# A change to a kernel

A Trainium2 kernel in raw Bass for eight cores. Each change is traced through the code before it is run; then its result is given, and at the end why.

## The inputs

From the reference program:

~~~python
kernel_name = 'mk_seq_postln_d1_jaxref_1024_da2124'
def setup_inputs(seed: int = 0):
    np.random.seed(seed)
    _w = jnp.asarray
    def _L0_attn_setup():
        import jax, jax.numpy as jnp
        import numpy as np
        B, T = (4, 2048)
        D_MODEL = 1024
        N_HEADS = 8
        HEAD_DIM = 256
        KV_LRANK = 64
        def _orthogonalize_per_head(w):
            chunks = w.reshape(N_HEADS, HEAD_DIM, D_MODEL)
            def ns(m):
                A = m @ m.T
                Bm = 1.5 * jnp.eye(HEAD_DIM, dtype=m.dtype) - 0.5 * A
                return Bm @ m
            return jax.vmap(ns)(chunks).reshape(w.shape)
        key = jax.random.key(seed)
        ks = jax.random.split(key, 6)
        def lin(k, out_dim, in_dim):
            bound = 1.0 / np.sqrt(in_dim)
            return jax.random.uniform(k, (out_dim, in_dim), jnp.float32, -bound, bound)
        Wq = _orthogonalize_per_head(lin(ks[0], N_HEADS * HEAD_DIM, D_MODEL))
        return {'x': jax.random.normal(ks[1], (B, T, D_MODEL), jnp.float32), 'Wq': Wq, 'Wkv_down': lin(ks[2], KV_LRANK, D_MODEL), 'Wk_up': lin(ks[3], N_HEADS * HEAD_DIM, KV_LRANK), 'Wv_up': lin(ks[4], N_HEADS * HEAD_DIM, KV_LRANK), 'Wo': lin(ks[5], D_MODEL, N_HEADS * HEAD_DIM)}
    _L0_attn_in = _L0_attn_setup()
    def _L0_ffn_setup():
        import jax, jax.numpy as jnp
        import numpy as np
        NUM_EXPERTS = 8
        EXPERT_CAPACITY = 2.0
        DIM = 1024
        HIDDEN_DIM = 4096
        key = jax.random.key(seed)
        k_x, k_g, k_w1, k_w2 = jax.random.split(key, 4)
        n, t, d, f, e = (8, 1024, DIM, HIDDEN_DIM, NUM_EXPERTS)
        x = jax.random.normal(k_x, (n, t, d), dtype=jnp.float32)
        gate_w = jax.random.normal(k_g, (e, d), dtype=jnp.float32) * 0.02
        w1 = jax.random.normal(k_w1, (e, d, f), dtype=jnp.float32) * 0.02
        w2 = jax.random.normal(k_w2, (e, f, d), dtype=jnp.float32) * 0.02
        return {'x': x, 'gate_w': gate_w, 'w1': w1, 'w2': w2}
    _L0_ffn_in = _L0_ffn_setup()
    _d = {
        "L0_attn_x": _L0_attn_in["x"],
        "L0_attn_Wq": _L0_attn_in["Wq"],
        "L0_attn_Wkv_down": _L0_attn_in["Wkv_down"],
        "L0_attn_Wk_up": _L0_attn_in["Wk_up"],
        "L0_attn_Wv_up": _L0_attn_in["Wv_up"],
        "L0_attn_Wo": _L0_attn_in["Wo"],
        "L0_ffn_gate_w": _L0_ffn_in["gate_w"],
        "L0_ffn_w1": _L0_ffn_in["w1"],
        "L0_ffn_w2": _L0_ffn_in["w2"],
    }
    _x0 = _d["L0_attn_x"]
    _d["L0_attn_x"] = jax.random.normal(jax.random.fold_in(jax.random.key(seed), 1), (16, 2048, 1024), dtype=_x0.dtype)
    del _x0
    return _d
~~~

## The kernel

This version passes the check below. Parts that the changes do not touch are left out, as marked.

~~~python
from contextlib import ExitStack
import numpy as np
import concourse.bass as bass
import concourse.mybir as mybir
from concourse.bass_utils import run_bass_kernel_spmd
from concourse.bass import IndirectOffsetOnAxis
F32 = mybir.dt.float32
BF16 = mybir.dt.bfloat16
U32 = mybir.dt.uint32
AF = mybir.ActivationFunctionType
ALU = mybir.AluOpType
AX = mybir.AxisListType
NB = 2
T = 2048
D = 1024
H = 8
HD = 256
LR = 64
FF = 4096
NE = 8
KS = 512
NBE = NB * NE
NIT = NE * NB
RPB = 32
NRAD = 15
EPS = 1e-5
BASE = 16512
KB = 1024
def pro_jobs(b):
    jobs = [("a", c, 0) for c in range(8)] if b == 0 else []
    jobs += [("lt", qc, 0) for qc in range(4)]
    jobs += [("nt", g, 0) for g in range(4)]
    jobs += [("q", p, qc) for qc in range(4) for p in range(4)]
    return jobs
def by_act(job):
    return 1 if job[0] in ("lt", "q") or (job[0] == "a" and job[1] % 2 == 0) else 0
def by_dve(job):
    return 1 if job[0] in ("nt", "q") or (job[0] == "a" and job[1] % 2 == 1) else 0
def act_upto(b, n):
    return sum(by_act(j) for bb in range(b) for j in pro_jobs(bb)) + sum(by_act(j) for j in pro_jobs(b)[:n + 1])
def dve_upto(b, n):
    return sum(by_dve(j) for bb in range(b) for j in pro_jobs(bb)) + sum(by_dve(j) for j in pro_jobs(b)[:n + 1])
def jobs_upto(b, n):
    return sum(len(pro_jobs(bb)) for bb in range(b)) + n + 1
def step_slot(b, s):
    return b * 9 * RPB + (0 if s == -2 else 8 + 9 * (s + 1))
def red_slot(b, s, j):
    return step_slot(b, s) + (j if s == -2 or j < 2 else j + 1)
def turn_slot(b, s):
    return step_slot(b, s) + (2 if s + 2 < RPB else 0)
def build():
    nc = bass.Bass("TRN2", target_bir_lowering=False)
    st = ExitStack()
    x_d = nc.dram_tensor("x", [NB, T, D], F32, kind="ExternalInput").ap()
    xT_d = nc.dram_tensor("xT", [NB, D, T], F32, kind="ExternalInput").ap()
    wq_d = nc.dram_tensor("wq", [H * HD, D], F32, kind="ExternalInput").ap()
    wkvT_d = nc.dram_tensor("wkvT", [D, LR], F32, kind="ExternalInput").ap()
    wk_d = nc.dram_tensor("wk", [H * HD, LR], F32, kind="ExternalInput").ap()
    wvp_d = nc.dram_tensor("wvp", [H * HD, 2 * LR], F32, kind="ExternalInput").ap()
    woT_d = nc.dram_tensor("woT", [H * HD, D], F32, kind="ExternalInput").ap()
    gwT_d = nc.dram_tensor("gwT", [D, NE], F32, kind="ExternalInput").ap()
    w1_d = nc.dram_tensor("w1", [NE, D, FF], F32, kind="ExternalInput").ap()
    w2_d = nc.dram_tensor("w2", [NE, FF, D], F32, kind="ExternalInput").ap()
    cst_d = nc.dram_tensor("cst", [128, 384], F32, kind="ExternalInput").ap()
    pt_d = nc.dram_tensor("pt", [128, 16, 2], F32, kind="ExternalInput").ap()
    dig_d = nc.dram_tensor("dig", [128, NRAD, 3], U32, kind="ExternalInput").ap()
    out_d = nc.dram_tensor("out", [NB, T, D], F32, kind="ExternalOutput").ap()
    xg_d = [nc.dram_tensor(f"xg{b}", [T, D], BF16, kind="Internal").ap() for b in range(NB)]
    ffna_d = [nc.dram_tensor(f"ffna{b}", [T, D], F32, kind="Internal").ap() for b in range(NB)]
    def sem(name):
        return st.enter_context(nc.semaphore(name))
    s_pj, s_p1, s_s, s_pv, s_wj, s_z = sem("s_pj"), sem("s_p1"), sem("s_s"), sem("s_pv"), sem("s_wj"), sem("s_z")
    s_ct, s_px, s_ij, s_xt, s_h, s_y = sem("s_ct"), sem("s_px"), sem("s_ij"), sem("s_xt"), sem("s_h"), sem("s_y")
    s_own, s_init, s_pjv, s_lz, s_p1v = sem("s_own"), sem("s_init"), sem("s_pjv"), sem("s_lz"), sem("s_p1v")
    s_neg, s_nrm, s_wjv, s_zd, s_var = sem("s_neg"), sem("s_nrm"), sem("s_wjv"), sem("s_zd"), sem("s_var")
    s_lg, s_par, s_eq, s_sel = sem("s_lg"), sem("s_par"), sem("s_eq"), sem("s_sel")
    s_bm, s_ix, s_xe, s_ys, s_l2v = (sem("s_bm"), sem("s_ix"), sem("s_xe"), sem("s_ys"), sem("s_l2v"))
    s_pja, s_exp, s_ln, s_rs, s_wja = sem("s_pja"), sem("s_exp"), sem("s_ln"), sem("s_rs"), sem("s_wja")
    s_sq, s_x1, s_gex, s_ge, s_l2a = sem("s_sq"), sem("s_x1"), sem("s_gex"), sem("s_ge"), sem("s_l2a")
    s_own_a = sem("s_own_a")
    s_qz = sem("s_qz")
    s_cst, s_sm, s_wq, s_wo, s_tab = sem("s_cst"), sem("s_sm"), sem("s_wq"), sem("s_wo"), sem("s_tab")
    s_xT = [sem(f"s_xT{b}") for b in range(NB)]
    s_mr = [sem(f"s_mr{i}") for i in range(2)]
    s_xl = [sem(f"s_xl{i}") for i in range(2)]
    s_x1f = [sem(f"s_x1f{i}") for i in range(2)]
    s_x1g = [sem(f"s_x1g{i}") for i in range(2)]
    s_w1 = [sem(f"s_w1_{p}") for p in range(4)]
    s_w2 = [sem(f"s_w2_{p}") for p in range(2)]
    s_gx = [sem(f"s_gx{a}") for a in range(4)]
    s_sc = [sem(f"s_sc{i}") for i in range(2)]
    s_l2 = [sem(f"s_l2_{i}") for i in range(8)]
    s_out = [sem(f"s_out{i}") for i in range(8)]
    def at(name, shape, dtype, off):
        return nc.alloc_sbuf_tensor_at(name, shape, dtype, offset=off).ap()
    R1 = BASE
    R2 = R1 + 48 * KB
    R3 = R2 + 32 * KB
    R4 = R3 + 32 * KB
    R5 = R4 + 16 * KB
    R6 = R5 + 32 * KB
# ... lines 102 to 105 left out
    xn_sb = at("xn", [128, 4, D], BF16, R6)
    xinT_sb = at("xinT", [128, 8, 512], BF16, R6 + 8 * KB)
    y_sb = at("y", [128, 4, D], F32, R6 + 16 * KB)
    l2a_sb = at("l2a", [128, 2, D], F32, R6)
    l2b_sb = at("l2b", [128, 8, D], F32, R1)
    wo_sb = at("wo", [128, 16, D], BF16, R1)
    xT_sb = at("xTs", [128, 8, T], BF16, R2)
    q_sb = at("qs", [128, H, T], BF16, R3)
# ... lines 114 to 117 left out
    wk_sb = at("wks", [128, 16, LR], BF16, R4 + 14 * KB)
    E_sb = at("E", [128, 8, 512], BF16, R5)
    oT_sb = at("oT", [128, 4, T], BF16, R5 + 8 * KB)
    zt_sb = at("zt", [128, 2, D], F32, R5 + 24 * KB)
    woT_sb = at("woTs", [128, 8, 512], BF16, R5 + 24 * KB)
    xt_sb = at("xt", [128, 2, D], F32, R6)
    rS_sb = at("rS", [128, 2, 512], F32, R6 + 4 * KB)
    junk_sb = at("junk", [128, D], BF16, R6 + 8 * KB)
    A_sb = at("A", [128, 8, 512], BF16, R6 + 10 * KB)
    wg_sb = at("wg", [128, 4, 1032], BF16, R6 + 18 * KB)
    wv_sb = at("wvs", [128, 16, 128], BF16, R6 + 18 * KB + 8256)
    wkg_sb = at("wkg", [128, 8, 72], BF16, R6 + 22 * KB + 8256)
    cand_sb = at("cand", [128, NBE, 3], U32, R5)
    cmp_sb = at("cmp", [128, NBE, 3, 16], BF16, R5 + 256)
    bsel_sb = at("bsel", [128, 2, NBE, 4], F32, R5 + 1792)
    part_sb = at("part", [128, 2, 48], BF16, R5 + 2304)
    gt_sb = at("gt", [128, NBE, 16], BF16, R5 + 2560)
    eq_sb = at("eq", [128, NBE, 16], BF16, R5 + 3072)
    inc_sb = at("inc", [128, 256], F32, R5 + 3584)
    exc_sb = at("exc", [128, 256], BF16, R5 + 4608)
    need_sb = at("need", [128, NBE], F32, R5 + 5120)
    pos_sb = at("pos", [128, 256], F32, R5 + 5184)
    tmp_sb = at("tmp", [128, 256], F32, R5 + 6208)
    tm2_sb = at("tm2", [128, 256], F32, R5 + 7232)
    pex_sb = at("pex", [128, 32, NE], F32, R5 + 8256)
    gsel_sb = at("gsel", [128, NBE, 16], BF16, R5 + 9280)
    res_sb = at("res", [128, 256], F32, R5 + 9792)
    dig_sb = at("digs", [128, NRAD, 3], U32, R5 + 10816)
    smk_sb = at("smk", [128, NBE, 16], F32, R5 + 11008)
    off = [R7]
    def keep(name, shape, dtype, size):
        o = off[0]
        off[0] += (size + 31) // 32 * 32
        return at(name, shape, dtype, o)
# ... lines 152 to 169 left out
    mean_sb = keep("mean", [128, 32], F32, 128)
    rstd_sb = keep("rstd", [128, 32], F32, 128)
    nmr_sb = keep("nmr", [128, 32], F32, 128)
# ... lines 173 to 181 left out
    ps_t = st.enter_context(nc.psum_tensor("ps", [128, 4096], F32))
    ps = [ps_t[:, q * 512:(q + 1) * 512] for q in range(8)]
    pw = [ps_t[:, 1024:2048], ps_t[:, 2048:3072]]
    psb = [ps[q].bitcast(BF16) for q in range(8)]
    def half(h):
        return slice(0, 64) if h % 2 == 0 else slice(64, 128)
    def other(h):
        return slice(64, 128) if h % 2 == 0 else slice(0, 64)
    with nc.Block() as blk:
# ... lines 191 to 233 left out
                def pv(n):
                    g, kp = n // 16, n % 16
                    h = g % H
                    if kp == 0 and g >= 2:
                        t.wait_ge(s_nrm, g - 1)
                    t.wait_ge(s_exp, n + 1)
                    t.matmul(ps[6 + g % 2], lv_sb[:, kp, 64:192] if h % 2 == 0 else lv_sb[:, kp, 0:128],
                             E_sb[:, n % 8, :], start=(kp == 0), stop=(kp == 15)).then_inc(s_pv, 1)
# ... lines 242 to 333 left out
            def slot_list(it):
                t.wait_ge(s_bm, it + 1)
                t.wait_ge(s_ix, it)
                for tp in range(16):
                    mm = t.matmul(ps[7][:, 0:20], B_sb[:, tp, :], R_sb[:, tp, :, :].rearrange("p a v -> p (a v)"),
                                  start=(tp == 0), stop=(tp == 15))
                mm.then_inc(s_ij, 1)
            def turn_rows(it, a):
                n = it * 4 + a
                t.wait_ge(s_gx[a], (it + 1) * 16)
                if n >= 2:
                    t.wait_ge(s_xe, n - 1)
                for c in range(8):
                    mm = t.transpose(psb[5 + n % 2][:, c * 128:(c + 1) * 128], xn_sb[:, a, c * 128:(c + 1) * 128],
                                     id_sb[:, :])
                mm.then_inc(s_xt, 1)
# ... lines 350 to 383 left out
        def vector_prog(v):
            n_own = [0]
            def own(inst):
                n_own[0] += 1
                inst.then_inc(s_own, 1)
                v.wait_ge(s_own, n_own[0])
# ... lines 390 to 397 left out
            for b in range(NB):
# ... lines 399 to 417 left out
                def normalise(g):
                    s = g % RPB
                    h, qc = s % H, s // H
                    v.wait_ge(s_rs, g + 1)
                    v.tensor_tensor(out=oT_sb[half(h), h // 2, qc * 512:(qc + 1) * 512], in0=ps[6 + g % 2][half(h), :],
                                    in1=rS_sb[half(h), g % 2, :], op=ALU.mult).then_inc(s_nrm, 1)
                for s in range(-2, RPB):
                    g = b * RPB + s
# ... lines 426 to 445 left out
                if b == 0:
                    for p in range(4):
                        v.wait_ge(s_wj, 2 * p + 2)
                        v.tensor_copy(wg_sb[:, p, 512:1024], ps[2 * p + 1]).then_inc(s_wjv, 1)
                    for p in range(4):
                        v.wait_ge(s_wj, 8 + p + 1)
                        v.tensor_copy(woT_sb[:, :, p * 128:(p + 1) * 128],
                                      psb[p].rearrange("p (c q) -> p c q", c=8)).then_inc(s_wjv, 1)
                    v.wait_ge(s_wj, 13)
                    v.tensor_copy(sg_sb[:, :], ps[4][:, 32:40])
                    v.tensor_copy(wg_sb[:, :, 1024:1032],
                                  ps[4][:, 0:32].rearrange("p (a e) -> p a e", a=4)).then_inc(s_wjv, 1)
                def residual(n):
                    u = n % 2
                    v.wait_ge(s_xl[u], (n // 2 + 1) * 16)
                    if n >= 2:
                        v.wait_ge(s_x1f[u], n // 2 * 16)
                        v.wait_ge(s_x1g[u], n // 2 * 16)
                    v.wait_ge(s_z, n + 1)
                    for dc in range(2):
                        v.scalar_tensor_tensor(out=zt_sb[:, u, dc * 512:(dc + 1) * 512], in0=ps[2 * u + dc], scalar=1.0,
                                               in1=xt_sb[:, u, dc * 512:(dc + 1) * 512], op0=ALU.mult, op1=ALU.add,
                                               accum_out=s1_sb[:, n, dc:dc + 1])
                    v.tensor_tensor(out=lg_sb[:, n, :], in0=ps[4 + u][:, 0:NE], in1=lg_sb[:, n, :],
                                    op=ALU.add).then_inc(s_zd, 1)
                def moments(n):
                    v.wait_ge(s_zd, n + 1)
                    own(v.tensor_scalar(out=mean_sb[:, n:n + 1], in0=s1_sb[:, n, 0:1], scalar1=s1_sb[:, n, 1:2],
                                        scalar2=-1.0 / D, op0=ALU.add, op1=ALU.mult))
                    v.wait_ge(s_sq, n + 1)
                    v.scalar_tensor_tensor(out=var_sb[:, n:n + 1], in0=mean_sb[:, n:n + 1],
                                           scalar=mean_sb[:, n:n + 1], in1=ssq_sb[:, n:n + 1], op0=ALU.mult,
                                           op1=ALU.subtract).then_inc(s_var, 1)
                for tp in range(16):
                    residual(b * 16 + tp)
                    if tp > 0:
                        moments(b * 16 + tp - 1)
                moments(b * 16 + 15)
            lg = lg_sb[:, :, :]
            full = [128, 32, NE]
            v.wait_ge(s_x1, 32)
            own(v.tensor_tensor(out=pex_sb[:, :, :], in0=mean_sb[:, :].unsqueeze(2).to_broadcast(full),
                                in1=sg_sb[:, :].unsqueeze(1).to_broadcast(full), op=ALU.mult))
            own(v.tensor_tensor(out=lg, in0=lg, in1=pex_sb[:, :, :], op=ALU.add))
            own(v.tensor_tensor(out=lg, in0=lg, in1=rstd_sb[:, :].unsqueeze(2).to_broadcast(full), op=ALU.mult))
            own(v.reduce_max(sm_sb[:, 0, :], lg, axis=AX.X))
            v.tensor_tensor(out=lg, in0=lg, in1=sm_sb[:, 0, :].unsqueeze(2).to_broadcast(full),
                            op=ALU.subtract).then_inc(s_lg, 1)
            v.wait_ge(s_gex, 1)
            own(v.reduce_sum(sm_sb[:, 0, :], pex_sb[:, :, :], axis=AX.X))
            own(v.reciprocal(sm_sb[:, 1, :], sm_sb[:, 0, :]))
# ... lines 497 to 500 left out
            P = P_sb[:, :, :]
            v.memset(bsel_sb[:, 0, :, 0:1], 0.0).then_inc(s_init, 1)
            v.memset(smk_sb[:, :, :], 1.0).then_inc(s_init, 1)
            v.wait_ge(s_init, 9)
            v.memset(smk_sb[:, :, 0:1], 0.0).then_inc(s_init, 1)
            v.wait_ge(s_tab, 2 * 16)
            for i in range(NRAD):
# ... lines 508 to 513 left out
                with nc.allow_low_precision(reason="counts up to 16 are exact"):
                    v.reduce_sum(part_sb[:, i % 2, :], cmp_sb[:, :, :, :], axis=AX.X).then_inc(s_par, 1)
                v.wait_ge(s_ct, i + 1)
                own(v.scalar_tensor_tensor(out=bsel_sb[:, i % 2, :, 1:4],
# ... lines 518 to 523 left out
            with nc.allow_low_precision(reason="counts up to 16 are exact"):
                v.reduce_sum(part_sb[:, 1, 0:NBE], gt_sb[:, :, :], axis=AX.X).then_inc(s_eq, 1)
            own(v.tensor_tensor(out=eq_sb[:, :, :], in0=P, in1=thr, op=ALU.is_equal))
            flat = "p a b -> p (a b)"
            def earlier(mask, s_done):
                own(v.tensor_tensor_scan(inc_sb[:, :], smk_sb[:, :, :].rearrange(flat), mask.rearrange(flat), 0.0,
                                         ALU.mult, ALU.add))
                v.tensor_tensor(out=exc_sb[:, :], in0=inc_sb[:, :], in1=mask.rearrange(flat),
                                op=ALU.subtract).then_inc(s_done, 1)
# ... lines 533 to 566 left out
            def column(it):
                return it % NB * NE + it // NB
            def slot_masks(it):
# ... lines 570 to 576 left out
                v.tensor_tensor(out=R_sb[:, :, :, :], in0=m4_sb[:, :, :].unsqueeze(3).to_broadcast([128, 16, 4, 5]),
                                in1=val_sb[:, c, :, :].unsqueeze(2).to_broadcast([128, 16, 4, 5]),
                                op=ALU.mult).then_inc(s_bm, 1)
            def slot_values(it):
                c = column(it)
                v.wait_ge(s_ij, it + 1)
                own(v.tensor_copy(ixf_sb[:, :, :].rearrange("p a v -> p (a v)"), ps[7][:, 0:20]))
                own(v.tensor_tensor(out=g_sb[:, c, :], in0=ixf_sb[:, :, 2], in1=ixf_sb[:, :, 3], op=ALU.add))
                own(v.tensor_tensor(out=g_sb[:, c, :], in0=g_sb[:, c, :], in1=ixf_sb[:, :, 4], op=ALU.add))
                v.scalar_tensor_tensor(out=ix_sb[:, c, :], in0=ixf_sb[:, :, 1], scalar=128.0, in1=ixf_sb[:, :, 0],
                                       op0=ALU.mult, op1=ALU.add).then_inc(s_ix, 1)
            def take_rows(it, a):
                n = it * 4 + a
                v.wait_ge(s_xt, n + 1)
                v.tensor_copy(xinT_sb[:, :, a * 128:(a + 1) * 128],
                              psb[5 + n % 2].rearrange("p (c q) -> p c q", c=8)).then_inc(s_xe, 1)
            def last_stats(tile, n):
                k = n % 4
                if n >= 4:
                    v.wait_ge(s_l2a, n - 3)
                v.bn_stats(bn_sb[:, k, 0, :], tile[:, 0:512])
                own(v.bn_stats(bn_sb[:, k, 1, :], tile[:, 512:1024]))
                own(v.bn_aggr(mv_sb[:, k, 0:2], bn_sb[:, k, :, :].rearrange("p a m -> p (a m)")))
                v.tensor_scalar(out=mv_sb[:, k, 2:3], in0=mv_sb[:, k, 0:1], scalar1=-1.0, scalar2=None,
                                op0=ALU.mult).then_inc(s_l2v, 1)
            slot_masks(0)
            slot_values(0)
# ... lines 604 to 607 left out
            for it in range(NIT):
# ... lines 609 to 614 left out
                for i in range(8):
                    dc, sp = i // 4, i % 4
                    v.wait_ge(s_y, it * 8 + i + 1)
                    v.tensor_scalar(out=y_sb[:, sp, dc * 512:(dc + 1) * 512], in0=ps[3 + i % 2],
                                    scalar1=g_sb[:, c, sp:sp + 1], scalar2=None, op0=ALU.mult).then_inc(s_ys, 1)
                    if 1 <= i <= 4 and it + 1 < NIT:
                        take_rows(it + 1, i - 1)
                    if it == NIT - 1:
                        for n in (2 * i, 2 * i + 1):
                            v.wait_ge(s_l2[n % 2], (n // 2 + 1) * 16)
                            last_stats(l2a_sb[:, n % 2, :], n)
            for n in range(16):
                v.wait_ge(s_l2[n % 8], ((8 if n % 8 < 2 else 0) + n // 8 + 1) * 16)
                last_stats(l2b_sb[:, n % 8, :], 16 + n)
        @blk.scalar
        def scalar_prog(c):
            n_own = [0]
            def own(inst):
                n_own[0] += 1
                inst.then_inc(s_own_a, 1)
                c.wait_ge(s_own_a, n_own[0])
            c.preload_act_table_set("natural_log_exp_and_others")
            c.wait_ge(s_init, 7)
            for b in range(NB):
# ... lines 639 to 650 left out
                def log_sum(g):
                    h = g % H
                    c.wait_ge(s_pv, (g + 1) * 16)
                    if g >= 2:
                        c.wait_ge(s_nrm, g - 1)
                    c.activation(out=rS_sb[half(h), g % 2, :], in_=ps[6 + g % 2][other(h), :],
                                 func=AF.Ln).then_inc(s_ln, 1)
                def inv_sum(g):
                    h = g % H
                    c.wait_ge(s_ln, g + 1)
                    c.activation(out=rS_sb[half(h), g % 2, :], in_=rS_sb[half(h), g % 2, :], func=AF.Exp,
                                 scale=-1.0).then_inc(s_rs, 1)
                for s in range(RPB):
                    g = b * RPB + s
                    for kp in range(16):
                        n = g * 16 + kp
# ... lines 667 to 673 left out
                        c.activation(out=E_sb[:, n % 8, :], in_=ps[n % 2], func=AF.Exp,
                                     scale=1.0 / 16.0).then_inc(s_exp, 1)
                log_sum((b + 1) * RPB - 1)
                inv_sum((b + 1) * RPB - 1)
                if b == 0:
                    for p in range(4):
                        c.wait_ge(s_wj, 2 * p + 1)
                        c.copy(wg_sb[:, p, 0:512], ps[2 * p]).then_inc(s_wja, 1)
                def apply(n):
                    u = n % 2
                    rstd = rstd_sb[:, n:n + 1]
                    c.wait_ge(s_var, n + 1)
                    own(c.activation(out=rstd, in_=var_sb[:, n:n + 1], func=AF.Ln, bias=eps_sb[:, :], scale=-1.0))
                    own(c.activation(out=rstd, in_=rstd, func=AF.Exp, scale=-0.5))
                    own(c.activation(out=nmr_sb[:, n:n + 1], in_=mean_sb[:, n:n + 1], func=AF.Identity, scale=rstd))
                    c.activation(out=zt_sb[:, u, :], in_=zt_sb[:, u, :], func=AF.Identity, bias=nmr_sb[:, n:n + 1],
                                 scale=rstd).then_inc(s_x1, 1)
                for tp in range(16):
                    n = b * 16 + tp
                    c.wait_ge(s_zd, n + 1)
                    if n > 0:
                        c.wait_ge(s_sq, n)
                    c.activation(out=junk_sb[:, :], in_=zt_sb[:, n % 2, :], func=AF.Square, scale=1.0 / 32.0,
                                 accum_out=ssq_sb[:, n:n + 1]).then_inc(s_sq, 1)
                    if tp > 0:
                        apply(n - 1)
                apply(b * 16 + 15)
            c.wait_ge(s_lg, 1)
            c.activation(out=pex_sb[:, :, :], in_=lg_sb[:, :, :], func=AF.Exp).then_inc(s_gex, 1)
            c.preload_act_table_set("gelu_and_others")
            for it in range(NIT):
                for j in range(32):
                    n = it * 32 + j
                    c.wait_ge(s_h, n + 1)
                    c.activation(out=hT_sb[:, j, :], in_=ps[n % 3], func=AF.Gelu).then_inc(s_ge, 1)
            c.preload_act_table_set("natural_log_exp_and_others")
            for n in range(NB * 16):
                tile = l2a_sb[:, n % 2, :] if n < 16 else l2b_sb[:, n % 8, :]
                mv = mv_sb[:, n % 4, :]
                c.wait_ge(s_l2v, n + 1)
                own(c.activation(out=mv[:, 3:4], in_=mv[:, 1:2], func=AF.Ln, bias=eps_sb[:, :]))
                own(c.activation(out=mv[:, 3:4], in_=mv[:, 3:4], func=AF.Exp, scale=-0.5))
                own(c.activation(out=mv[:, 4:5], in_=mv[:, 2:3], func=AF.Identity, scale=mv[:, 3:4]))
                c.activation(out=tile, in_=tile, func=AF.Identity, bias=mv[:, 4:5],
                             scale=mv[:, 3:4]).then_inc(s_l2a, 1)
        @blk.gpsimd
        def gpsimd_prog(g):
            g.dma_start(out=id_sb[:, :], in_=cst_d[:, 0:128]).then_inc(s_cst, 16)
            g.dma_start(out=up_sb[:, :], in_=cst_d[:, 128:256]).then_inc(s_cst, 16)
# ... lines 723 to 732 left out
            g.dma_start(out=wo_sb[:, :, :], in_=woT_d.rearrange("(c p) f -> p c f", p=128)).then_inc(s_wo, 16)
            def load_w1(e, p):
                g.dma_start(out=w1_sb[p][:, :, :],
                            in_=w1_d[e, :, p * 1024:(p + 1) * 1024].rearrange("(c p) f -> p c f", p=128)).then_inc(
                                s_w1[p], 16)
            def load_w2(e, dc):
                g.dma_start(out=w2_sb[dc][:, :, :],
                            in_=w2_d[e, :, dc * 512:(dc + 1) * 512].rearrange("(c p) d -> p c d", p=128)).then_inc(
                                s_w2[dc], 16)
            def store_rows(b):
                for tp in range(16):
                    n = b * 16 + tp
                    g.wait_ge(s_x1, n + 1)
                    g.dma_start(out=xg_d[b][tp * 128:(tp + 1) * 128, :], in_=zt_sb[:, n % 2, :]).then_inc(
                        s_x1g[n % 2], 16)
            g.wait_ge(s_pj, 8)
            g.memset(q_sb[64:128, :, :], 0.0).then_inc(s_qz, 1)
            g.wait_ge(s_pj, jobs_upto(0, len(pro_jobs(0)) - 1))
            for c in range(8):
                g.dma_start(out=xT_sb[:, c, :], in_=xT_d[1, c * 128:(c + 1) * 128, :]).then_inc(s_xT[1], 16)
            g.wait_ge(s_wj, 8)
            store_rows(0)
            for p in range(3):
                load_w1(0, p)
            g.wait_ge(s_pj, jobs_upto(1, len(pro_jobs(1)) - 1))
            load_w2(0, 0)
            g.wait_ge(s_pv, NB * RPB * 16)
            g.wait_ge(s_p1v, NB * RPB * 9)
            load_w1(0, 3)
            load_w2(0, 1)
            store_rows(1)
            def gather(it):
                b, e = it % NB, it // NB
                g.wait_ge(s_ix, it + 1)
                for a in range(4):
                    if it > 0:
                        g.wait_ge(s_xt, (it - 1) * 4 + a + 1)
                    g.indirect_dma_start(
                        out=xn_sb[:, a, :], out_offset=None, in_=xg_d[b][:, :],
                        in_offset=IndirectOffsetOnAxis(ix_sb[:, b * NE + e, a:a + 1], 0)).then_inc(s_gx[a], 16)
            for u in range(2):
                g.wait_ge(s_x1f[u], NB * 8 * 16)
                g.wait_ge(s_x1g[u], NB * 8 * 16)
            gather(0)
            for it in range(NIT):
                b, e = it % NB, it // NB
                if it + 1 < NIT:
                    gather(it + 1)
                if b == NB - 1 and e + 1 < NE:
                    for p in range(4):
                        g.wait_ge(s_h, it * 32 + (p + 1) * 8)
                        load_w1(e + 1, p)
                    g.wait_ge(s_y, it * 8 + 4)
                    load_w2(e + 1, 0)
                for sp in range(4):
# ... lines 788 to 790 left out
                    g.indirect_dma_start(
                        out=ffna_d[b][:, :],
                        out_offset=IndirectOffsetOnAxis(ix_sb[:, b * NE + e, sp:sp + 1], 0),
                        in_=y_sb[:, sp, :], in_offset=None, compute_op=ALU.add).then_inc(s_sc[it % 2], 16)
                if b == NB - 1 and e + 1 < NE:
                    g.wait_ge(s_y, it * 8 + 8)
                    load_w2(e + 1, 1)
        @blk.sync
        def sync_prog(y):
            y.dma_start(out=pt_sb[:, :, :], in_=pt_d[:, :, :]).then_inc(s_tab, 16)
            def load_x(n):
                y.dma_start(out=xt_sb[:, n % 2, :],
                            in_=x_d[n // 16, n % 16 * 128:(n % 16 + 1) * 128, :]).then_inc(s_xl[n % 2], 16)
            for b in range(NB):
                for r in range(RPB):
                    g = b * RPB + r
                    h, qc = r % H, r // H
                    slot = turn_slot(b, r - 1)
                    y.wait_ge(s_p1v, slot + 1)
                    for j in range(4):
                        q0 = qc * 512 + j * 128
                        y.dma_start(out=q_sb[64:65, h, q0:q0 + 128], in_=tT_sb[j:j + 1, g % 2, :]).then_inc(
                            s_mr[g % 2], 16)
                y.wait_ge(s_nrm, (b + 1) * RPB)
                if b == 0:
                    y.wait_ge(s_wj, 13)
                load_x(b * 16)
                load_x(b * 16 + 1)
                for tp in range(16):
                    n = b * 16 + tp
                    y.wait_ge(s_x1, n + 1)
                    y.dma_start(out=ffna_d[b][tp * 128:(tp + 1) * 128, :], in_=zt_sb[:, n % 2, :]).then_inc(
                        s_x1f[n % 2], 16)
                    if tp + 2 < 16:
                        y.wait_ge(s_zd, n + 1)
                        load_x(n + 2)
            y.dma_start(out=dig_sb[:, :, :], in_=dig_d[:, :, :]).then_inc(s_tab, 16)
            y.wait_ge(s_sc[0], NE * 64)
            y.wait_ge(s_xt, NIT * 4)
            for n in range(2):
                y.dma_start(out=l2a_sb[:, n, :], in_=ffna_d[0][n * 128:(n + 1) * 128, :]).then_inc(s_l2[n], 16)
            for n in range(16):
                y.wait_ge(s_l2a, n + 1)
                y.dma_start(out=out_d[0, n * 128:(n + 1) * 128, :], in_=l2a_sb[:, n % 2, :]).then_inc(s_out[n % 2], 16)
                if n + 2 < 16:
                    y.wait_ge(s_out[n % 2], (n // 2 + 1) * 16)
                    y.dma_start(out=l2a_sb[:, n % 2, :],
                                in_=ffna_d[0][(n + 2) * 128:(n + 3) * 128, :]).then_inc(s_l2[n % 2], 16)
            for u in range(2):
                y.wait_ge(s_out[u], 8 * 16)
            y.wait_ge(s_sc[1], NE * 64)
            for n in range(8):
                y.dma_start(out=l2b_sb[:, n, :], in_=ffna_d[1][n * 128:(n + 1) * 128, :]).then_inc(s_l2[n], 16)
            for n in range(16):
                y.wait_ge(s_l2a, 16 + n + 1)
                y.dma_start(out=out_d[1, n * 128:(n + 1) * 128, :], in_=l2b_sb[:, n % 8, :]).then_inc(s_out[n % 8], 16)
                if n < 8:
                    y.wait_ge(s_out[n], ((8 if n < 2 else 0) + 1) * 16)
                    y.dma_start(out=l2b_sb[:, n, :],
                                in_=ffna_d[1][(n + 8) * 128:(n + 9) * 128, :]).then_inc(s_l2[n], 16)
            for u in range(8):
                y.wait_ge(s_out[u], ((8 if u < 2 else 0) + 2) * 16)
    st.close()
    return nc
def kernel(L0_attn_x, L0_attn_Wq, L0_attn_Wkv_down, L0_attn_Wk_up, L0_attn_Wv_up,
           L0_attn_Wo, L0_ffn_gate_w, L0_ffn_w1, L0_ffn_w2):
    x = np.ascontiguousarray(L0_attn_x)
    xT = np.ascontiguousarray(x.transpose(0, 2, 1))
    wq = np.ascontiguousarray(L0_attn_Wq)
    wkvT = np.ascontiguousarray(np.asarray(L0_attn_Wkv_down).T)
    wk = np.ascontiguousarray(L0_attn_Wk_up)
    wvp = np.zeros((H * HD, 2 * LR), np.float32)
    for h in range(H):
        wvp[h * HD:(h + 1) * HD, h % 2 * LR:(h % 2 + 1) * LR] = np.asarray(L0_attn_Wv_up)[h * HD:(h + 1) * HD]
    woT = np.ascontiguousarray(np.asarray(L0_attn_Wo).T)
    gwT = np.ascontiguousarray(np.asarray(L0_ffn_gate_w).T)
    w1 = np.ascontiguousarray(L0_ffn_w1)
    w2 = np.ascontiguousarray(L0_ffn_w2)
    k = np.arange(128)
    cst = np.concatenate([np.eye(128), k[:, None] < k[None, :], np.broadcast_to(k[None, :], (128, 128))],
                         axis=1).astype(np.float32)
    pt = np.stack([np.broadcast_to(k[:, None], (128, 16)), np.broadcast_to(np.arange(16)[None, :], (128, 16))],
                  axis=2).astype(np.float32)
    digits = [[d << (2 * (NRAD - 1 - i)) for d in (1, 2, 3)] for i in range(NRAD)]
    dig = np.ascontiguousarray(np.broadcast_to(np.array(digits, np.uint32)[None], (128, NRAD, 3)))
    nc = build()
    in_maps = []
    for c in range(8):
        in_maps.append({
            "x": np.ascontiguousarray(x[2 * c:2 * c + 2]), "xT": np.ascontiguousarray(xT[2 * c:2 * c + 2]),
            "wq": wq, "wkvT": wkvT, "wk": wk, "wvp": wvp, "woT": woT,
            "gwT": gwT, "w1": w1, "w2": w2, "cst": cst, "pt": np.ascontiguousarray(pt), "dig": dig,
        })
    res = run_bass_kernel_spmd(nc, in_maps, core_ids=list(range(8)))
    out = np.concatenate([r["out"] for r in res.results], axis=0)
    return out.reshape(16, T, D).astype(np.float32)
~~~

## The check

Each version is built for the chip and then run in the instruction-level simulator with its race detector on. The run must end, and the outputs must be finite and agree with the reference within bounds. A version can fail by a data race, a semaphore race, a deadlock, NaN or inf, wrong values, a read of memory that it has not written, or a refusal by the build. The simulator fills memory that was never written with NaN and refuses most reads of bytes that still belong to an earlier tile. The race detector takes semaphore waits and drains, with what follows from them, as order. Queue order serves between TensorE's matmuls and transposes, except in the row-tile case below; on another engine it does not order a compute instruction's write after an earlier compute instruction's read, whatever the distance. It also counts as data races, when nothing orders them, two engines on one PSUM bank and 32-partition quadrant, reads included; two matmuls from different row tiles of one tiling mode into one bank and quadrant; and two Pool instructions in which different Q7 cores both read or both write the same 16 partitions, the cores being counted from each operand's start partition. A wait on an engine's compute instruction covers its earlier compute instructions. Most reads of SBUF or PSUM bytes last written under another tensor's name are refused, padding included.

## Change 1, to the kernel above

~~~diff
--- before.py
+++ after.py
@@ -73,24 +73,26 @@
     s_ct, s_px, s_ij, s_xt, s_h, s_y = sem("s_ct"), sem("s_px"), sem("s_ij"), sem("s_xt"), sem("s_h"), sem("s_y")
     s_own, s_init, s_pjv, s_lz, s_p1v = sem("s_own"), sem("s_init"), sem("s_pjv"), sem("s_lz"), sem("s_p1v")
     s_neg, s_nrm, s_wjv, s_zd, s_var = sem("s_neg"), sem("s_nrm"), sem("s_wjv"), sem("s_zd"), sem("s_var")
+    s_x1v = sem("s_x1v")
     s_lg, s_par, s_eq, s_sel = sem("s_lg"), sem("s_par"), sem("s_eq"), sem("s_sel")
     s_bm, s_ix, s_xe, s_ys, s_l2v = (sem("s_bm"), sem("s_ix"), sem("s_xe"), sem("s_ys"), sem("s_l2v"))
     s_pja, s_exp, s_ln, s_rs, s_wja = sem("s_pja"), sem("s_exp"), sem("s_ln"), sem("s_rs"), sem("s_wja")
-    s_sq, s_x1, s_gex, s_ge, s_l2a = sem("s_sq"), sem("s_x1"), sem("s_gex"), sem("s_ge"), sem("s_l2a")
+    s_sq, s_rstd, s_x1a, s_gex, s_ge = sem("s_sq"), sem("s_rstd"), sem("s_x1a"), sem("s_gex"), sem("s_ge")
+    s_l2a = sem("s_l2a")
     s_own_a = sem("s_own_a")
     s_qz = sem("s_qz")
     s_cst, s_sm, s_wq, s_wo, s_tab = sem("s_cst"), sem("s_sm"), sem("s_wq"), sem("s_wo"), sem("s_tab")
     s_xT = [sem(f"s_xT{b}") for b in range(NB)]
     s_mr = [sem(f"s_mr{i}") for i in range(2)]
-    s_xl = [sem(f"s_xl{i}") for i in range(2)]
-    s_x1f = [sem(f"s_x1f{i}") for i in range(2)]
-    s_x1g = [sem(f"s_x1g{i}") for i in range(2)]
+    s_xl = [sem(f"s_xl{i}") for i in range(4)]
+    s_x1f = [sem(f"s_x1f{i}") for i in range(4)]
+    s_x1g = [sem(f"s_x1g{i}") for i in range(4)]
     s_w1 = [sem(f"s_w1_{p}") for p in range(4)]
     s_w2 = [sem(f"s_w2_{p}") for p in range(2)]
     s_gx = [sem(f"s_gx{a}") for a in range(4)]
     s_sc = [sem(f"s_sc{i}") for i in range(2)]
-    s_l2 = [sem(f"s_l2_{i}") for i in range(8)]
-    s_out = [sem(f"s_out{i}") for i in range(8)]
+    s_l2 = [sem(f"s_l2_{i}") for i in range(16)]
+    s_out = [sem(f"s_out{i}") for i in range(16)]
     def at(name, shape, dtype, off):
         return nc.alloc_sbuf_tensor_at(name, shape, dtype, offset=off).ap()
     R1 = BASE
@@ -106,8 +108,7 @@
     xn_sb = at("xn", [128, 4, D], BF16, R6)
     xinT_sb = at("xinT", [128, 8, 512], BF16, R6 + 8 * KB)
     y_sb = at("y", [128, 4, D], F32, R6 + 16 * KB)
-    l2a_sb = at("l2a", [128, 2, D], F32, R6)
-    l2b_sb = at("l2b", [128, 8, D], F32, R1)
+    l2_sb = [at(f"l2_{n}", [128, D], F32, R1 + n * 4 * KB if n < 12 else R4 + (n - 12) * 4 * KB) for n in range(16)]
     wo_sb = at("wo", [128, 16, D], BF16, R1)
     xT_sb = at("xTs", [128, 8, T], BF16, R2)
     q_sb = at("qs", [128, H, T], BF16, R3)
@@ -118,9 +119,9 @@
     wk_sb = at("wks", [128, 16, LR], BF16, R4 + 14 * KB)
     E_sb = at("E", [128, 8, 512], BF16, R5)
     oT_sb = at("oT", [128, 4, T], BF16, R5 + 8 * KB)
-    zt_sb = at("zt", [128, 2, D], F32, R5 + 24 * KB)
+    zt_sb = [at(f"zt{u}", [128, D], F32, R5 + (24 * KB, 28 * KB, 0, 4 * KB)[u]) for u in range(4)]
     woT_sb = at("woTs", [128, 8, 512], BF16, R5 + 24 * KB)
-    xt_sb = at("xt", [128, 2, D], F32, R6)
+    xt_sb = at("xt", [128, 4, D], F32, R1 + 32 * KB)
     rS_sb = at("rS", [128, 2, 512], F32, R6 + 4 * KB)
     junk_sb = at("junk", [128, D], BF16, R6 + 8 * KB)
     A_sb = at("A", [128, 8, 512], BF16, R6 + 10 * KB)
@@ -456,15 +457,15 @@
                     v.tensor_copy(wg_sb[:, :, 1024:1032],
                                   ps[4][:, 0:32].rearrange("p (a e) -> p a e", a=4)).then_inc(s_wjv, 1)
                 def residual(n):
-                    u = n % 2
-                    v.wait_ge(s_xl[u], (n // 2 + 1) * 16)
-                    if n >= 2:
-                        v.wait_ge(s_x1f[u], n // 2 * 16)
-                        v.wait_ge(s_x1g[u], n // 2 * 16)
+                    u, w = n % 2, n % 4
+                    v.wait_ge(s_xl[w], (n // 4 + 1) * 16)
+                    if n >= 4:
+                        v.wait_ge(s_x1f[w], n // 4 * 16)
+                        v.wait_ge(s_x1g[w], n // 4 * 16)
                     v.wait_ge(s_z, n + 1)
                     for dc in range(2):
-                        v.scalar_tensor_tensor(out=zt_sb[:, u, dc * 512:(dc + 1) * 512], in0=ps[2 * u + dc], scalar=1.0,
-                                               in1=xt_sb[:, u, dc * 512:(dc + 1) * 512], op0=ALU.mult, op1=ALU.add,
+                        v.scalar_tensor_tensor(out=zt_sb[w][:, dc * 512:(dc + 1) * 512], in0=ps[2 * u + dc], scalar=1.0,
+                                               in1=xt_sb[:, w, dc * 512:(dc + 1) * 512], op0=ALU.mult, op1=ALU.add,
                                                accum_out=s1_sb[:, n, dc:dc + 1])
                     v.tensor_tensor(out=lg_sb[:, n, :], in0=ps[4 + u][:, 0:NE], in1=lg_sb[:, n, :],
                                     op=ALU.add).then_inc(s_zd, 1)
@@ -476,14 +477,22 @@
                     v.scalar_tensor_tensor(out=var_sb[:, n:n + 1], in0=mean_sb[:, n:n + 1],
                                            scalar=mean_sb[:, n:n + 1], in1=ssq_sb[:, n:n + 1], op0=ALU.mult,
                                            op1=ALU.subtract).then_inc(s_var, 1)
+                def apply(n):
+                    v.wait_ge(s_rstd, n + 1)
+                    v.tensor_scalar(out=zt_sb[n % 4], in0=zt_sb[n % 4], scalar1=mean_sb[:, n:n + 1],
+                                    scalar2=rstd_sb[:, n:n + 1], op0=ALU.add, op1=ALU.mult).then_inc(s_x1v, 1)
                 for tp in range(16):
-                    residual(b * 16 + tp)
+                    n = b * 16 + tp
+                    residual(n)
                     if tp > 0:
-                        moments(b * 16 + tp - 1)
+                        moments(n - 1)
+                    if tp > 2 and tp % 2 == 1:
+                        apply(n - 2)
                 moments(b * 16 + 15)
+                apply(b * 16 + 15)
             lg = lg_sb[:, :, :]
             full = [128, 32, NE]
-            v.wait_ge(s_x1, 32)
+            v.wait_ge(s_rstd, 32)
             own(v.tensor_tensor(out=pex_sb[:, :, :], in0=mean_sb[:, :].unsqueeze(2).to_broadcast(full),
                                 in1=sg_sb[:, :].unsqueeze(1).to_broadcast(full), op=ALU.mult))
             own(v.tensor_tensor(out=lg, in0=lg, in1=pex_sb[:, :, :], op=ALU.add))
@@ -621,11 +630,11 @@
                         take_rows(it + 1, i - 1)
                     if it == NIT - 1:
                         for n in (2 * i, 2 * i + 1):
-                            v.wait_ge(s_l2[n % 2], (n // 2 + 1) * 16)
-                            last_stats(l2a_sb[:, n % 2, :], n)
+                            v.wait_ge(s_l2[n], 16)
+                            last_stats(l2_sb[n], n)
             for n in range(16):
-                v.wait_ge(s_l2[n % 8], ((8 if n % 8 < 2 else 0) + n // 8 + 1) * 16)
-                last_stats(l2b_sb[:, n % 8, :], 16 + n)
+                v.wait_ge(s_l2[n], 2 * 16)
+                last_stats(l2_sb[n], 16 + n)
         @blk.scalar
         def scalar_prog(c):
             n_own = [0]
@@ -660,6 +669,10 @@
                     c.wait_ge(s_ln, g + 1)
                     c.activation(out=rS_sb[half(h), g % 2, :], in_=rS_sb[half(h), g % 2, :], func=AF.Exp,
                                  scale=-1.0).then_inc(s_rs, 1)
+                if b > 0:
+                    for u in range(4):
+                        c.wait_ge(s_x1f[u], b * 4 * 16)
+                        c.wait_ge(s_x1g[u], b * 4 * 16)
                 for s in range(RPB):
                     g = b * RPB + s
                     for kp in range(16):
@@ -679,25 +692,27 @@
                     for p in range(4):
                         c.wait_ge(s_wj, 2 * p + 1)
                         c.copy(wg_sb[:, p, 0:512], ps[2 * p]).then_inc(s_wja, 1)
-                def apply(n):
-                    u = n % 2
+                def scale(n):
                     rstd = rstd_sb[:, n:n + 1]
                     c.wait_ge(s_var, n + 1)
                     own(c.activation(out=rstd, in_=var_sb[:, n:n + 1], func=AF.Ln, bias=eps_sb[:, :], scale=-1.0))
-                    own(c.activation(out=rstd, in_=rstd, func=AF.Exp, scale=-0.5))
-                    own(c.activation(out=nmr_sb[:, n:n + 1], in_=mean_sb[:, n:n + 1], func=AF.Identity, scale=rstd))
-                    c.activation(out=zt_sb[:, u, :], in_=zt_sb[:, u, :], func=AF.Identity, bias=nmr_sb[:, n:n + 1],
-                                 scale=rstd).then_inc(s_x1, 1)
+                    c.activation(out=rstd, in_=rstd, func=AF.Exp, scale=-0.5).then_inc(s_rstd, 1)
+                    if n % 2 == 0:
+                        c.wait_ge(s_rstd, n + 1)
+                        own(c.activation(out=nmr_sb[:, n:n + 1], in_=mean_sb[:, n:n + 1], func=AF.Identity,
+                                         scale=rstd))
+                        c.activation(out=zt_sb[n % 4], in_=zt_sb[n % 4], func=AF.Identity, bias=nmr_sb[:, n:n + 1],
+                                     scale=rstd).then_inc(s_x1a, 1)
                 for tp in range(16):
                     n = b * 16 + tp
                     c.wait_ge(s_zd, n + 1)
                     if n > 0:
                         c.wait_ge(s_sq, n)
-                    c.activation(out=junk_sb[:, :], in_=zt_sb[:, n % 2, :], func=AF.Square, scale=1.0 / 32.0,
+                    c.activation(out=junk_sb[:, :], in_=zt_sb[n % 4], func=AF.Square, scale=1.0 / 32.0,
                                  accum_out=ssq_sb[:, n:n + 1]).then_inc(s_sq, 1)
                     if tp > 0:
-                        apply(n - 1)
-                apply(b * 16 + 15)
+                        scale(n - 1)
+                scale(b * 16 + 15)
             c.wait_ge(s_lg, 1)
             c.activation(out=pex_sb[:, :, :], in_=lg_sb[:, :, :], func=AF.Exp).then_inc(s_gex, 1)
             c.preload_act_table_set("gelu_and_others")
@@ -707,15 +722,21 @@
                     c.wait_ge(s_h, n + 1)
                     c.activation(out=hT_sb[:, j, :], in_=ps[n % 3], func=AF.Gelu).then_inc(s_ge, 1)
             c.preload_act_table_set("natural_log_exp_and_others")
+            def store_out(n):
+                c.wait_ge(s_l2a, n + 1)
+                c.dma_start(out=out_d[n // 16, n % 16 * 128:(n % 16 + 1) * 128, :],
+                            in_=l2_sb[n % 16]).then_inc(s_out[n % 16], 16)
             for n in range(NB * 16):
-                tile = l2a_sb[:, n % 2, :] if n < 16 else l2b_sb[:, n % 8, :]
                 mv = mv_sb[:, n % 4, :]
                 c.wait_ge(s_l2v, n + 1)
                 own(c.activation(out=mv[:, 3:4], in_=mv[:, 1:2], func=AF.Ln, bias=eps_sb[:, :]))
                 own(c.activation(out=mv[:, 3:4], in_=mv[:, 3:4], func=AF.Exp, scale=-0.5))
                 own(c.activation(out=mv[:, 4:5], in_=mv[:, 2:3], func=AF.Identity, scale=mv[:, 3:4]))
-                c.activation(out=tile, in_=tile, func=AF.Identity, bias=mv[:, 4:5],
+                c.activation(out=l2_sb[n % 16], in_=l2_sb[n % 16], func=AF.Identity, bias=mv[:, 4:5],
                              scale=mv[:, 3:4]).then_inc(s_l2a, 1)
+                if n > 0:
+                    store_out(n - 1)
+            store_out(NB * 16 - 1)
         @blk.gpsimd
         def gpsimd_prog(g):
             g.dma_start(out=id_sb[:, :], in_=cst_d[:, 0:128]).then_inc(s_cst, 16)
@@ -742,9 +763,8 @@
             def store_rows(b):
                 for tp in range(16):
                     n = b * 16 + tp
-                    g.wait_ge(s_x1, n + 1)
-                    g.dma_start(out=xg_d[b][tp * 128:(tp + 1) * 128, :], in_=zt_sb[:, n % 2, :]).then_inc(
-                        s_x1g[n % 2], 16)
+                    g.wait_ge(s_x1a if n % 2 == 0 else s_x1v, n // 2 + 1)
+                    g.dma_start(out=xg_d[b][tp * 128:(tp + 1) * 128, :], in_=zt_sb[n % 4]).then_inc(s_x1g[n % 4], 16)
             g.wait_ge(s_pj, 8)
             g.memset(q_sb[64:128, :, :], 0.0).then_inc(s_qz, 1)
             g.wait_ge(s_pj, jobs_upto(0, len(pro_jobs(0)) - 1))
@@ -752,7 +772,7 @@
                 g.dma_start(out=xT_sb[:, c, :], in_=xT_d[1, c * 128:(c + 1) * 128, :]).then_inc(s_xT[1], 16)
             g.wait_ge(s_wj, 8)
             store_rows(0)
-            for p in range(3):
+            for p in range(2):
                 load_w1(0, p)
             g.wait_ge(s_pj, jobs_upto(1, len(pro_jobs(1)) - 1))
             load_w2(0, 0)
@@ -761,6 +781,8 @@
             load_w1(0, 3)
             load_w2(0, 1)
             store_rows(1)
+            g.wait_ge(s_zd, NB * 16)
+            load_w1(0, 2)
             def gather(it):
                 b, e = it % NB, it // NB
                 g.wait_ge(s_ix, it + 1)
@@ -770,9 +792,9 @@
                     g.indirect_dma_start(
                         out=xn_sb[:, a, :], out_offset=None, in_=xg_d[b][:, :],
                         in_offset=IndirectOffsetOnAxis(ix_sb[:, b * NE + e, a:a + 1], 0)).then_inc(s_gx[a], 16)
-            for u in range(2):
-                g.wait_ge(s_x1f[u], NB * 8 * 16)
-                g.wait_ge(s_x1g[u], NB * 8 * 16)
+            for u in range(4):
+                g.wait_ge(s_x1f[u], NB * 4 * 16)
+                g.wait_ge(s_x1g[u], NB * 4 * 16)
             gather(0)
             for it in range(NIT):
                 b, e = it % NB, it // NB
@@ -799,8 +821,10 @@
         def sync_prog(y):
             y.dma_start(out=pt_sb[:, :, :], in_=pt_d[:, :, :]).then_inc(s_tab, 16)
             def load_x(n):
-                y.dma_start(out=xt_sb[:, n % 2, :],
-                            in_=x_d[n // 16, n % 16 * 128:(n % 16 + 1) * 128, :]).then_inc(s_xl[n % 2], 16)
+                if n >= 4:
+                    y.wait_ge(s_zd, n - 3)
+                y.dma_start(out=xt_sb[:, n % 4, :],
+                            in_=x_d[n // 16, n % 16 * 128:(n % 16 + 1) * 128, :]).then_inc(s_xl[n % 4], 16)
             for b in range(NB):
                 for r in range(RPB):
                     g = b * RPB + r
@@ -811,45 +835,25 @@
                         q0 = qc * 512 + j * 128
                         y.dma_start(out=q_sb[64:65, h, q0:q0 + 128], in_=tT_sb[j:j + 1, g % 2, :]).then_inc(
                             s_mr[g % 2], 16)
-                y.wait_ge(s_nrm, (b + 1) * RPB)
-                if b == 0:
-                    y.wait_ge(s_wj, 13)
-                load_x(b * 16)
-                load_x(b * 16 + 1)
+                for i in range(4):
+                    load_x(b * 16 + i)
                 for tp in range(16):
                     n = b * 16 + tp
-                    y.wait_ge(s_x1, n + 1)
-                    y.dma_start(out=ffna_d[b][tp * 128:(tp + 1) * 128, :], in_=zt_sb[:, n % 2, :]).then_inc(
-                        s_x1f[n % 2], 16)
-                    if tp + 2 < 16:
-                        y.wait_ge(s_zd, n + 1)
-                        load_x(n + 2)
+                    y.wait_ge(s_x1a if n % 2 == 0 else s_x1v, n // 2 + 1)
+                    y.dma_start(out=ffna_d[b][tp * 128:(tp + 1) * 128, :], in_=zt_sb[n % 4]).then_inc(s_x1f[n % 4], 16)
+                    if tp + 4 < 16:
+                        load_x(n + 4)
             y.dma_start(out=dig_sb[:, :, :], in_=dig_d[:, :, :]).then_inc(s_tab, 16)
             y.wait_ge(s_sc[0], NE * 64)
-            y.wait_ge(s_xt, NIT * 4)
-            for n in range(2):
-                y.dma_start(out=l2a_sb[:, n, :], in_=ffna_d[0][n * 128:(n + 1) * 128, :]).then_inc(s_l2[n], 16)
             for n in range(16):
-                y.wait_ge(s_l2a, n + 1)
-                y.dma_start(out=out_d[0, n * 128:(n + 1) * 128, :], in_=l2a_sb[:, n % 2, :]).then_inc(s_out[n % 2], 16)
-                if n + 2 < 16:
-                    y.wait_ge(s_out[n % 2], (n // 2 + 1) * 16)
-                    y.dma_start(out=l2a_sb[:, n % 2, :],
-                                in_=ffna_d[0][(n + 2) * 128:(n + 3) * 128, :]).then_inc(s_l2[n % 2], 16)
-            for u in range(2):
-                y.wait_ge(s_out[u], 8 * 16)
+                y.wait_ge(s_h, (NIT - 1) * 32 + (n // 4 + 1) * 8)
+                y.dma_start(out=l2_sb[n], in_=ffna_d[0][n * 128:(n + 1) * 128, :]).then_inc(s_l2[n], 16)
             y.wait_ge(s_sc[1], NE * 64)
-            for n in range(8):
-                y.dma_start(out=l2b_sb[:, n, :], in_=ffna_d[1][n * 128:(n + 1) * 128, :]).then_inc(s_l2[n], 16)
             for n in range(16):
-                y.wait_ge(s_l2a, 16 + n + 1)
-                y.dma_start(out=out_d[1, n * 128:(n + 1) * 128, :], in_=l2b_sb[:, n % 8, :]).then_inc(s_out[n % 8], 16)
-                if n < 8:
-                    y.wait_ge(s_out[n], ((8 if n < 2 else 0) + 1) * 16)
-                    y.dma_start(out=l2b_sb[:, n, :],
-                                in_=ffna_d[1][(n + 8) * 128:(n + 9) * 128, :]).then_inc(s_l2[n], 16)
-            for u in range(8):
-                y.wait_ge(s_out[u], ((8 if u < 2 else 0) + 2) * 16)
+                y.wait_ge(s_out[n], 16)
+                y.dma_start(out=l2_sb[n], in_=ffna_d[1][n * 128:(n + 1) * 128, :]).then_inc(s_l2[n], 16)
+            for n in range(16):
+                y.wait_ge(s_out[n], 2 * 16)
     st.close()
     return nc
 def kernel(L0_attn_x, L0_attn_Wq, L0_attn_Wkv_down, L0_attn_Wk_up, L0_attn_Wv_up,
~~~

### Trace

1. The diff in order:
- Semaphores: `s_x1` is replaced by `s_rstd`, `s_x1a`, `s_x1v`. `s_xl`, `s_x1f`, `s_x1g` grow from 2 to 4, `s_l2` and `s_out` from 8 to 16.
- Buffers: `l2a`/`l2b` become sixteen tiles `l2_sb[n]` in R1 and R4. `zt_sb` becomes four tiles, at R5+24K, R5+28K, R5+0, R5+4K. `xt_sb` becomes four slots at R1+32K.
- Vector: `residual` indexes by `w = n % 4`. A new `apply` scales odd tiles. Routing starts on `s_rstd` 32 instead of `s_x1` 32. The final statistics read `l2_sb`.
- Scalar: batch 1 waits on the `s_x1f`/`s_x1g` semaphores before its steps. `scale` applies even tiles only. The output DMAs move here.
- Gpsimd: `store_rows` waits by parity. `load_w1(0, 2)` moves after `store_rows(1)` and `s_zd` 32. The waits before the gathers cover four slots.
- Sync: `load_x` gets a `s_zd` wait. The waits on `s_nrm` and `s_wj` 13 go. The final loads are rebuilt.

2. Semaphore count. The printed list holds 86 before; the change adds three names for one (+2), 2 each for three lists (+6) and 8 each for two lists (+16), so 110. The Trainium skill's overview gives 256 per NeuronCore, of which some are reserved; the list fits.

3. Counts of the split apply. Vector runs `if tp > 2 and tp % 2 == 1: apply(n - 2)`: tp=3 gives tile 1, tp=9 tile 7, tp=15 tile 13, then `apply(b * 16 + 15)`. That is 8 odd tiles per batch in ascending order. Scalar raises `s_x1a` on 8 even tiles. Consumers wait for `n // 2 + 1`: tile 0 waits for 1, tile 15 for 8, tile 31 for 16. Each count names its own tile.

4. Can the four-slot rotation deadlock? `residual(5)` waits `s_x1f[1] >= 16`, the store of tile 1, which was applied at tp=3. `residual(7)` needs tile 3, applied at tp=5; `residual(19)` needs tile 15, applied at the end of batch 0. `apply(n - 2)` at tp=3 needs `s_rstd` 2: scalar's `scale(1)` follows Square of tile 2, which needs `s_zd` 3, and `residual(2)` ran at tp=2; `moments(1)` followed it. At the end `scale(15)` needs `s_var` 16 from `moments(15)`, which precedes `apply(15)`. Every wait is met by earlier work.

5. Order and arithmetic inside one tile. `apply` writes zt in place after `s_rstd >= n + 1`; scalar's Square of tile n is earlier on scalar, and a wait on an engine's compute instruction covers its earlier compute instructions. The `mean` write was waited on by `own`. The constant is `-1.0 / D`, so `mean_sb` holds minus the mean and add-then-multiply gives (z - mean) * rstd. The pointer scalars are both fp32 `[P, 1]`; the Vector skill page requires that the two share a dtype. For even tiles `c.wait_ge(s_rstd, n + 1)` guards the read of rstd. All this agrees with the old formula.

6. `xt` at R1+32K, 16 KB, ends at R1+48K. `wo_sb` takes R1..R1+32K, so they are disjoint. The definitions of the w1 tiles are left out; the moves fit `w1_sb[2]` there, since its first load now waits `s_zd >= NB * 16`, which follows every read of xt. Slot reuse: `load_x(4)` waits `s_zd` 1, `load_x(16)` waits 13, `load_x(31)` waits 28, each the residual of tile n-4. The removed `s_nrm` and `s_wj` waits protected `rS` and `wg` under the old R6 address, which xt has left. Other tenants of R1+32K in batch 0 would be in unprinted lines, so nothing is claimed about them.

7. zt[2] and zt[3] share R5+0..8K with `E_sb`. First direction: `residual(2)` writes zt[2] after `s_z`, and the last `pv` reads of E precede the normalise steps whose oT the z products consume on TensorE. Other direction: batch 1's exps overwrite the stored tiles; scalar now waits `s_x1f[u]` and `s_x1g[u]` at `b * 4 * 16` = 64 for all four u, four tiles per slot. Batch 0 to batch 1 is ordered by those eight waits.

8. What else lies in R5+0..8K after batch 1? Among others the routing scratch: `cand` at R5, `cmp` at R5+256, `bsel` at R5+1792, `part` at R5+2304, `gt`, `eq`, `inc`, `exc` from 2560 on, `need` at 5120, `pos` at 5184, `tmp` at 6208, `tm2` at 7232. Zt[2] is bytes 0..4095 and zt[3] is 4096..8191. The old zt lay at R5+24K..32K, clear of all of it; `smk` at 11008 (1024 bytes) is the highest, ending at 12032. Does anything order the stores of tiles 30 and 31 before the scratch is written?

9. The readers: sync issues `in_=zt_sb[n % 4]` for n=30 into `ffna_d`, raising `s_x1f[2]`; gpsimd issues the same tile into `xg_d`, raising `s_x1g[2]`. Both read zt[2], bytes R5+0..4095, and complete as the eighth DMA on their semaphores, value 128. Tile 31 does the same on index 3.

10. The writer: vector, after `own(v.reciprocal(...))`, issues `v.memset(bsel_sb[:, 0, :, 0:1], 0.0)`. Slot 0 of `bsel` has elements 0:1 of each group of four, at bytes R5+1792, 1808, ..., 2032. All are within zt[2].

11. Vector's waits before it. `residual(30)` waits `s_x1f[2] >= 7 * 16` = 112, which ends at tile 26; that is vector's last printed wait on that index, and `residual(31)` likewise reaches 112 on index 3. Then `s_zd`, `s_sq`, `s_rstd` 32 and `s_gex` 1. `s_rstd` and `s_gex` come from scalar, and scalar's waits on `s_x1f`/`s_x1g` are the batch 1 ones at 64, tiles 0 to 15. Neither covers 128. The scalar activation of tile 30 itself is ordered by `s_gex`, but it is the source of the stores, not their completion.

12. Could `pex` meet the hazard sooner? It starts at 8256, past 8191, and oT under it was consumed before `s_zd` 32. It closes.

13. Could a later wait still order the other scratch? `v.wait_ge(s_tab, 2 * 16)` comes after the memset, and the `dig` DMA is issued by sync after the stores. Gpsimd's stores of tiles 30 and 31 are on another queue than the `dig` DMA, so dig's arrival would not prove them done. The only waits for 128, `NB * 4 * 16`, are on gpsimd before `gather(0)`, later than the routing scratch.

14. Original lines 497 to 500 stand between the reciprocal and the memset and are not printed. The diff leaves them as they were; a wait there on the old two-entry lists would have needed counts the four-entry lists no longer reach. The unordered pair rests on printed lines.

15. The tail. `l2_sb[0..3]` loads wait `s_h >= 488`, and `l2_sb[12..15]` wait 512, the end of each quarter of the last hidden product. Second loads wait `s_out[n]` 16, and `store_out(n)` waits `s_l2a` n+1. Scalar and sync are both permitted HWDGE issuers. `last_stats` for tile 15 on vector needs only loads and `s_l2a` 12, which follows the gelus. The tail closes.

16. Forecast: the memset of `bsel` against the stores of tile 30 from zt[2] has no order on any schedule, by semaphores or otherwise; later scratch against tile 31 repeats it. The earlier steps found no deadlock and no wrong arithmetic. A data race between vector and the two store DMAs is expected.

Verdict before the run: it fails with a data race (chance of passing: 6 in 100).

### Result

The version failed with a data race.

~~~text
RaceCondition: Single-core race (core 0)
WRITE(bsel_93) without proper synchronization with prior op READ(zt2_81) that updates s_x1g2 to 128, but this WRITE only waited on s_x1g2 >= 112. The prior op is SDMA packets on SWDGE queue 0 (qPoolDynamic) engines 0,1,2,3,4,5,6,7,8,9,10,11,12,13,14,15 (#63 on engine 0).
Prior Instruction I-25730 :  PL DMACopy out=[dt.bfloat16@xg1_set+1835008:[[1024, 128], [1, 1024]]] in=[dt.float32@zt2_81_set:[[1024, 128], [1, 1024]]] queue=qPoolDynamic mode=Copy oob_is_err=True cce_op=AluOpType.bypass single_packet=False ant_dge_precooked=False  update:S[s_x1g2]+=16
Current Instruction I-19439 : DVE Memset out=[dt.float32@bsel_93_set:[[128, 128], [4, 16]]] mode=Const constant=0  update:S[s_init]++1
~~~

## Trying a fix

Step 11 found it: the `bsel` memset (current, DVE) carries vector's `s_x1g[2]` wait of 112, while tile 30's store (prior, Pool) from zt[2] raises it to 128. Vector needs all eight store semaphores at 128 before the scratch, which also covers tile 31.

~~~diff
--- before.py
+++ after.py
@@ -501,4 +501,7 @@
             v.tensor_tensor(out=lg, in0=lg, in1=sm_sb[:, 0, :].unsqueeze(2).to_broadcast(full),
                             op=ALU.subtract).then_inc(s_lg, 1)
+            for u in range(4):
+                v.wait_ge(s_x1f[u], NB * 4 * 16)
+                v.wait_ge(s_x1g[u], NB * 4 * 16)
             v.wait_ge(s_gex, 1)
             own(v.reduce_sum(sm_sb[:, 0, :], pex_sb[:, :, :], axis=AX.X))
~~~

Each slot is stored eight times per list, so 128 is the exact total and orders both sync's and gpsimd's reads before every scratch write. The stores need only `s_x1a` 16 and `s_x1v` 16, both supplied before these waits, so no cycle arises. No later increment disturbs the counts. What remains is a fault hidden behind this one, for instance at R1+32K or in the rebuilt tail, where some tenants are unprinted. Chance of passing: 87 in 100.

The patched version passed the check.

The pass confirms that the waits remove the reported race; a chip was not used. The patch cures it but orders more than needed: only slots 2 and 3 share bytes with the scratch, so "needs all eight" is false and four waits suffice. "The stores need only `s_x1a` 16 and `s_x1v` 16" omits gpsimd's `s_pj`, `s_pv` and `s_p1v` waits, met by earlier work. "Before every scratch write" is too wide: vector's first write of `pex` comes before these waits, and scalar's write of `pex` and the `dig` DMA do not follow them either. Both tiles lie past the end of zt[3] at R5+8191, so no race follows. Placed before `s_gex`, the waits also order the sum and the reciprocal after the stores.

## Why change 1 failed

The deciding rule, from the message and the Trainium skill's DMA page, is that only the full completion count proves that a DMA has finished. A rotation wait covers the slot's previous use and leaves its last one open.

Before the change `zt_sb` lay at R5+24 KB, clear of the routing scratch, which ends at R5+12032, so no wait for the last stores was needed there. A chip could store zeros in tile 30's rows (not run).

The trace in hindsight. Steps 8 to 11 decided it, and the message confirms their pair and both counts. Recounted: semaphores 86 and 110, seven in-loop odd tiles plus one, `bsel` slot 0 starting at bytes 1792 to 2032, scratch end 12032. One sentence of step 6 is false: the removed `s_wj` wait did not protect `wg` from the old `xt`, since `wg` starts at R6+18 KB and the old `xt` ended at R6+8 KB. Of the tenants that it names, only `rS`, at R6+4 KB, lay under the old `xt`. The verdict does not rest on it. The last sentence of step 13 is also false where it puts gpsimd's waits for 128 later than the routing scratch. They stand before `gather(0)` and its `s_ix` wait, and nothing orders them after the scratch. They do not help, because no printed wait of vector before the memset depends on anything that gpsimd does after them.

Steps 6 and 14 leaned on left-out lines. The result settles step 14's doubt: no unprinted wait reached 128. The patched version keeps the moved `xt_sb`, the split apply and the tail, so the doubts over those close under the simulator. The trace's second pair, later scratch against tile 31, follows from the printed offsets and counts; the message does not name it, and the patched version orders it.

To carry over. When a buffer gains slots placed over another phase's scratch, find who still reads the last slots: a rotation wait covers only the previous use, so the next phase's writer is safe from those reads once it is ordered after the final completion count, by its own wait or through another engine's, or if it uses separate bytes.
